# A change to a kernel

A Trainium2 kernel in Tile for eight cores. Each change is traced through the code before it is run; then its result is given, and at the end why.

## The inputs

From the reference program:

~~~python
kernel_name = 'mk_xattn_ffn_d1_seqx_r4_c6ec25'
~~~

The reference program's inputs, by name, type and shape, before any split over the cores:

~~~text
x: bfloat16 [16, 128, 256]
ctx_1024: bfloat16 [16, 128, 256]
L0_xattn_wqg: bfloat16 [256]
L0_xattn_bqg: bfloat16 [256]
L0_xattn_wkg: bfloat16 [256]
L0_xattn_bkg: bfloat16 [256]
L0_xattn_wvg: bfloat16 [256]
L0_xattn_bvg: bfloat16 [256]
L0_xattn_wql: bfloat16 [256]
L0_xattn_bql: bfloat16 [256]
L0_xattn_wkl: bfloat16 [256]
L0_xattn_bkl: bfloat16 [256]
L0_xattn_wvl: bfloat16 [256]
L0_xattn_bvl: bfloat16 [256]
L0_xattn_wp: bfloat16 [256]
L0_xattn_bp: bfloat16 [256]
L0_ffn_gate_w: bfloat16 [256, 8]
L0_ffn_w1: bfloat16 [8, 256, 1024]
L0_ffn_b1: bfloat16 [8, 1024]
L0_ffn_w2: bfloat16 [8, 1024, 256]
L0_ffn_b2: bfloat16 [8, 256]
~~~

## The kernel

This version passes the check below.

~~~python
import concourse.bass as bass
import concourse.tile as tile
from concourse import mybir
from concourse.libnrt import PhysicalAddress, get_dma_mask_from_physical, logical_to_physical_core_id
BF = mybir.dt.bfloat16
F16 = mybir.dt.float16
F32 = mybir.dt.float32
I32 = mybir.dt.int32
ALU = mybir.AluOpType
ACTF = mybir.ActivationFunctionType
AX = mybir.AxisListType
ET = mybir.EngineType
def input_shard_spec():
    ax = ("core_a", "core_b", "hbm")
    return {"x": (ax, None, None), "ctx_1024": (ax, None, None)}
def kernel(tc, ins, outs):
    nc = tc.nc
    P = 128
    x, ctx, out = ins["x"], ins["ctx_1024"], outs[0]
    L = lambda n: ins["L0_xattn_" + n]
    row = lambda ap: ap[:].unsqueeze(0)
    V, A, G, T, S = nc.vector, nc.scalar, nc.gpsimd, nc.tensor, nc.sync
    with (
        tc.sbuf_pool(name="const", bufs=1) as cp,
        tc.sbuf_pool(name="wk", bufs=1) as wp,
        tc.sbuf_pool(name="wgt", bufs=1) as wg,
        tc.sbuf_pool(name="hp", bufs=2) as hp,
        tc.psum_pool(name="pa", bufs=3) as pa,
        tc.psum_pool(name="ph", bufs=3) as ph,
        tc.psum_pool(name="po_", bufs=2) as pp,
        tc.manual_schedule(engines={ET.PE, ET.Activation, ET.DVE, ET.Pool, ET.SP}),
    ):
        def bank(shape, dt, name, pool=None):
            pool = pool or pa
            return pool.tile(shape, dt, name=name, tag="bank")
        xs = wp.tile([P, 2, 256], BF, name="xs")
        cs = wp.tile([P, 2, 256], BF, name="cs")
        wq = cp.tile([P, 2, 256], BF, name="wq")
        krow = cp.tile([P, 2, 2, 256], BF, name="krow")
        brow = cp.tile([P, 2, 256], BF, name="brow")
        vv = cp.tile([5, 256], BF, name="vv")
        wpr = cp.tile([1, 256], BF, name="wpr")
        gw = cp.tile([P, 2, 8], BF, name="gw")
        b1r = cp.tile([64, 128], BF, name="b1r")
        b2r = cp.tile([8, 256], BF, name="b2r")
        w1t = [wg.tile([P, 2, 1024], BF, name=f"w1_{e}") for e in range(8)]
        w2t = [wg.tile([P, 8, 256], BF, name=f"w2_{e}") for e in range(8)]
        def load_w(i):
            e, j = i // 4, i % 4
            if j < 2:
                S.dma_start(out=w1t[e][:, j, :], in_=ins["L0_ffn_w1"][e, j * 128:(j + 1) * 128, :])
            else:
                k = j - 2
                S.dma_start(out=w2t[e][:, 4 * k:4 * k + 4, :], in_=ins["L0_ffn_w2"][e, k * 512:(k + 1) * 512, :].rearrange("(t p) d -> p t d", p=P))
        vrow = lambda i: vv[i:i + 1, :]
        A.preload_act_table_set("natural_log_exp_and_others")
        S.dma_start(out=xs[:], in_=x[:, :, :].rearrange("b n c -> n b c"))
        A.dma_start(out=cs[:], in_=ctx[:, :, :].rearrange("b n c -> n b c"))
        bro = lambda n: row(L(n)).to_broadcast([P, 256])
        S.dma_start(out=krow[:, 0, 0, :], in_=bro("wkg"))
        A.dma_start(out=wq[:, 0, :], in_=bro("wqg"))
        S.dma_start(out=krow[:, 0, 1, :], in_=bro("wkl"))
        A.dma_start(out=wq[:, 1, :], in_=bro("wql"))
        S.dma_start(out=gw[:], in_=ins["L0_ffn_gate_w"][:, :].rearrange("(k p) e -> p k e", p=P))
        S.dma_start(out=wpr[:], in_=row(L("wp")))
        for i, n in ((1, "wvg"), (3, "bvg"), (0, "bp")):
            S.dma_start(out=vrow(i), in_=row(L(n)))
        ident = cp.tile([P, P], BF, name="ident")
        V.memset(ident[:], 0.0)
        G.affine_select(out=ident[:], in_=ident[:], compare_op=ALU.not_equal, fill=1.0, base=0, pattern=[[-1, P]], channel_multiplier=1)
        for i, n in ((0, "bqg"), (1, "bql")):
            G.dma_start(out=brow[:, i, :], in_=bro(n))
        for i, n in ((0, "bkg"), (1, "bkl")):
            G.dma_start(out=krow[:, 1, i, :], in_=bro(n))
        for i, n in ((2, "wvl"), (4, "bvl")):
            G.dma_start(out=vrow(i), in_=row(L(n)))
        for i in range(3):
            load_w(i)
        S.dma_start(out=b1r[:], in_=ins["L0_ffn_b1"][:, :].rearrange("e (t f) -> (e t) f", f=128))
        load_w(3)
        load_w(4)
        S.dma_start(out=b2r[:], in_=ins["L0_ffn_b2"][:, :])
        for i in range(5, 32):
            load_w(i)
        tri = cp.tile([P, P], BF, name="tri")
        ones = cp.tile([P, P], BF, name="ones")
        tie = cp.tile([1, 2, 8], BF, name="tie")
        epsc = cp.tile([P, 1], F32, name="epsc")
        aTb = [wp.tile([P, 4, P], BF, name=f"aTb{b}") for b in range(2)]
        V.memset(ones[:], 1.0)
        V.memset(epsc[:], 1e-5)
        ci = wp.tile([1, 12], I32, name="ci")
        for i, c in enumerate((1, 2, 256)):
            V.memset(ci[0:1, 8 + i:9 + i], c)
        co = wp.tile([1, 8], I32, name="co")
        pre = [wp.tile([P, 2, 12], BF, name=f"pre{i}") for i in range(3)]
        for t in pre:
            V.memset(t[:], 0.0)
        gz = cp.tile([P, 2, 2, 2, 8], BF, name="gz")
        V.memset(gz[:], 0.0)
        for b in range(2):
            V.memset(aTb[b][:], 0.0)
        i64 = cp.tile([P, 64], BF, name="i64")
        ctp = bank([P, 2, 2, 128], BF, "ctp")
        xtp = bank([P, 2, 2, 128], BF, "xtp")
        warm = [bank([P, 4, 128], F32, "warm0")]
        def keep_warm(n):
            for _ in range(n):
                T.matmul(warm[-1][:, 0, :], lhsT=ones[:], rhs=ones[:], start=True, stop=True)
        st = wp.tile([P, 2, 6], F32, name="st")
        mv = wp.tile([P, 2, 2], F32, name="mv")
        rs = wp.tile([P, 2], F32, name="rs")
        q0 = wp.tile([P, 2, 256], BF, name="q0")
        qq = wp.tile([P, 2, 2, 256], BF, name="qq")
        kk = [wp.tile([P, 2, 256], BF, name=f"kk{b}") for b in range(2)]
        gmean = cp.tile([P, 8], F32, name="gmean")
        gwc = cp.tile([P, 2, 8], F32, name="gwc")
        wp2 = cp.tile([P, 2], F32, name="wp2")
        xT = wp.tile([P, 2, 2, 128], BF, name="xT")
        cT = wp.tile([P, 2, 2, 128], BF, name="cT")
        colp = bank([P, 12], F32, "colp", ph)
        for b in range(2):
            V.bn_stats(out=st[:, b, :], in_=xs[:, b, :])
            V.bn_aggr(out=mv[:, b, :], in_=st[:, b, :])
            A.activation(out=rs[:, b:b + 1], in_=mv[:, b, 1:2], func=ACTF.Ln, bias=epsc[:], scale=1.0)
            A.activation(out=rs[:, b:b + 1], in_=rs[:, b:b + 1], func=ACTF.Exp, scale=-0.5)
        def mk_kk(eng, b, g):
            eng.tensor_tensor(out=kk[b][:, g, :], in0=cs[:, b, :], in1=krow[:, 0, g, :], op=ALU.mult)
        def mk_q0(b):
            V.tensor_scalar(out=q0[:, b, :], in0=xs[:, b, :], scalar1=mv[:, b, 0:1], scalar2=rs[:, b:b + 1], op0=ALU.subtract, op1=ALU.mult)
        def mk_qq(b, g):
            V.tensor_tensor(out=qq[:, b, g, :], in0=q0[:, b, :], in1=wq[:, g, :], op=ALU.mult)
        mk_kk(G, 1, 0)
        mk_kk(V, 0, 0)
        mk_q0(0)
        mk_kk(V, 0, 1)
        mk_qq(0, 0)
        mk_qq(0, 1)
        mk_q0(1)
        mk_kk(V, 1, 1)
        mk_qq(1, 0)
        mk_qq(1, 1)
        for h in range(2):
            for b in range(2):
                T.transpose(ctp[:, h, b, :], cs[:, b, h * 128:(h + 1) * 128], ident[:])
        for h in range(2):
            for b in range(2):
                T.transpose(xtp[:, h, b, :], xs[:, b, h * 128:(h + 1) * 128], ident[:])
        A.copy(out=cT[:], in_=ctp[:])
        A.copy(out=xT[:], in_=xtp[:])
        scs = [bank([P, 4, 64], F32, f"sc{b}", ph) for b in range(2)]
        begun = {}
        def sc_mm(b, bq, bk, gs=(0, 1), stop=False):
            for g in gs:
                for p in range(2):
                    for u in range(2):
                        c = p * 128 + u * 64
                        lt = brow[:, g, c:c + 64] if bq else qq[:, b, g, c:c + 64]
                        rt = krow[:, 1, g, c:c + 64] if bk else kk[b][:, g, c:c + 64]
                        T.matmul(scs[b][u * 64:(u + 1) * 64, g * 2 + p, :], lhsT=lt, rhs=rt, start=(b, u) not in begun, stop=(stop and g == 1 and p == 1), skip_group_check=True)
                        begun[b, u] = True
        for b in range(2):
            sc_mm(b, True, True)
        sc_mm(0, True, False)
        for g in range(2):
            sc_mm(0, False, True, (g,))
            sc_mm(0, False, False, (g,), stop=True)
        sc_mm(1, True, False)
        for h in range(2):
            T.matmul(colp[:, 8 + h:9 + h], lhsT=wpr[0:1, h * 128:(h + 1) * 128], rhs=ones[0:1, 0:1], start=True, stop=True)
        for k in range(2):
            T.matmul(colp[:, 0:8], lhsT=ones[:], rhs=gw[:, k, :], start=(k == 0), stop=(k == 1))
        for g in range(2):
            sc_mm(1, False, True, (g,))
            sc_mm(1, False, False, (g,), stop=True)
        colb = bank([P, 2, 6], BF, "colb", pp)
        for h in range(2):
            T.transpose(colb[:, h, 0:5], vv[:, h * 128:(h + 1) * 128], ident[0:5, 0:5])
        mxs = [wp.tile([P, 2, 4], F32, name=f"mx{b}") for b in range(2)]
        def row_max(b):
            V.tensor_reduce(out=mxs[b][:, 0, :], in_=scs[b][:], axis=AX.X, op=ALU.max)
        def neg_max(b):
            V.tensor_scalar(out=mxs[b][:, 1, :], in0=mxs[b][:, 0, :], scalar1=-1.0 / 16.0, scalar2=None, op0=ALU.mult)
        row_max(0)
        V.tensor_scalar(out=gmean[:], in0=colp[:, 0:8], scalar1=1.0 / 256.0, scalar2=None, op0=ALU.mult)
        neg_max(0)
        A.activation(out=wp2[:], in_=colp[:, 8:10], func=ACTF.Copy, scale=2.0)
        V.tensor_tensor(out=gwc[:], in0=gw[:], in1=gmean[:].unsqueeze(1).to_broadcast([P, 2, 8]), op=ALU.subtract)
        G.tensor_tensor(out=i64[:], in0=ident[:, 0:64], in1=ident[:, 64:128], op=ALU.add)
        tiei = cp.tile([1, 2, 8], F32, name="tiei")
        G.iota(tiei[:], pattern=[[0, 2], [1, 8]], base=0, channel_multiplier=0, allow_small_or_imprecise_dtypes=True)
        G.tensor_scalar(out=tie[:], in0=tiei[:], scalar1=-1e-30, scalar2=None, op0=ALU.mult)
        gh = cp.tile([P, 2, 2, 8], BF, name="gh")
        gwp = cp.tile([P, 2, 8], F32, name="gwp")
        gph = cp.tile([P, 2, 2, 8], BF, name="gph")
        G.tensor_copy(out=gh[:, 0, :, :], in_=gwc[:])
        G.tensor_tensor(out=gh[:, 1, :, :], in0=gwc[:], in1=gh[:, 0, :, :], op=ALU.subtract)
        G.tensor_tensor(out=gwp[:], in0=gwc[:], in1=wp2[:].unsqueeze(2).to_broadcast([P, 2, 8]), op=ALU.mult)
        G.tensor_copy(out=gph[:, 0, :, :], in_=gwp[:])
        G.tensor_tensor(out=gph[:, 1, :, :], in0=gwp[:], in1=gph[:, 0, :, :], op=ALU.subtract)
        for u in range(2):
            G.tensor_copy(out=gz[u * 64:(u + 1) * 64, u, :, :, :], in_=gph[u * 64:(u + 1) * 64, :, :, :])
        w64 = cp.tile([P, 2, 64], BF, name="w64")
        for p in range(2):
            A.activation(out=w64[:, p, :], in_=i64[:], func=ACTF.Copy, scale=wp2[:, p:p + 1])
        vT = {(g, h): wp.tile([P, 2, 128], BF, name=f"vT{g}{h}") for g in range(2) for h in range(2)}
        exs = [wp.tile([P, 4, 64], F32, name=f"ex{b}") for b in range(2)]
        sms = [wp.tile([P, 4], F32, name=f"sm{b}") for b in range(2)]
        ats = [wp.tile([P, 4, 64], BF, name=f"at{b}") for b in range(2)]
        rcs = [wp.tile([P, 4], F32, name=f"r{b}") for b in range(2)]
        dif = wp.tile([P, 4, 64], F32, name="dif")
        vcol = cp.tile([P, 2, 6], F32, name="vcol")
        bpc = cp.tile([P, 2], BF, name="bpc")
        def recip(b, js):
            V.reciprocal(out=rcs[b][:, js], in_=sms[b][:, js])
        def norm_a(b, js):
            V.tensor_tensor(out=ats[b][:, js, :], in0=exs[b][:, js, :], in1=rcs[b][:, js].unsqueeze(2).to_broadcast([P, 2, 64]), op=ALU.mult)
        ja, jb = slice(0, 2), slice(2, 4)
        def mk_vT(eng, g, h):
            eng.tensor_scalar(out=vT[g, h][:], in0=cT[:, h, :, :], scalar1=vcol[:, h, 1 + g:2 + g], scalar2=vcol[:, h, 3 + g:4 + g], op0=ALU.mult, op1=ALU.add)
        row_max(1)
        V.tensor_copy(out=vcol[:, :, 0:5], in_=colb[:, :, 0:5])
        V.tensor_tensor(out=dif[:], in0=scs[1][:], in1=mxs[1][:, 0, :].unsqueeze(2).to_broadcast([P, 4, 64]), op=ALU.subtract)
        for j in range(4):
            A.activation(out=exs[0][:, j, :], in_=scs[0][:, j, :], func=ACTF.Exp, scale=1.0 / 16.0, bias=mxs[0][:, 1, j:j + 1], accum_out=sms[0][:, j:j + 1])
        A.activation(out=exs[1][:], in_=dif[:], func=ACTF.Exp, scale=1.0 / 16.0)
        V.tensor_copy(out=bpc[:], in_=colb[:, :, 0])
        recip(0, ja)
        mk_vT(V, 0, 0)
        norm_a(0, ja)
        recip(0, jb)
        mk_vT(V, 1, 0)
        norm_a(0, jb)
        V.tensor_reduce(out=sms[1][:], in_=exs[1][:], axis=AX.X, op=ALU.add)
        recip(1, slice(0, 4))
        norm_a(1, ja)
        norm_a(1, jb)
        mk_vT(G, 0, 1)
        A.activation(out=vT[1, 1][:], in_=cT[:, 1, :, :], func=ACTF.Identity, scale=vcol[:, 1, 2:3], bias=vcol[:, 1, 4:5])
        iotap1 = cp.tile([P, 512], F16, name="iotap1")
        G.affine_select(out=tri[:], in_=ones[:], compare_op=ALU.is_ge, fill=0.0, base=0, pattern=[[1, P]], channel_multiplier=-1)
        G.iota(iotap1[:], pattern=[[1, 512]], base=1, channel_multiplier=0, allow_small_or_imprecise_dtypes=True)
        yT = wp.tile([P, 2, 768], BF, name="yT")
        yl = [wp.tile([P, 2, 256], BF, name=f"yl{i}") for i in range(2)]
        for t in yl:
            G.memset(t[:], 0.0)
        zps = bank([P, 2, 8], F32, "zps", ph)
        T.matmul(zps[:], lhsT=ones[0:1, :], rhs=tie[:], start=True, stop=False, skip_group_check=True)
        for b in range(2):
            for p in range(2):
                for l in range(2):
                    T.matmul(zps[:, b, :], lhsT=xT[:, p, b, :], rhs=gh[:, l, p, :], start=False, stop=False, skip_group_check=True)
                    T.matmul(zps[:, b, :], lhsT=bpc[:, p:p + 1].to_broadcast([P, P]), rhs=gh[:, l, p, :], start=False, stop=False, skip_group_check=True)
        pos = []
        def po_pre(b):
            po = bank([P, 256], F32, f"po{b}", pp)
            T.matmul(po[:], lhsT=ident[:], rhs=xs[:, b, :], start=True, stop=False, skip_group_check=True)
            T.matmul(po[:], lhsT=ones[0:1, :], rhs=vv[0:1, :], start=False, stop=False, skip_group_check=True)
            pos.append(po)
        po_pre(0)
        po_pre(1)
        wps, whi = [None] * 2, [None] * 2
        atps = [[None] * 2 for _ in range(2)]
        def w_mm(b):
            wps[b] = bank([P, 4, 2, 8], F32, f"wps{b}")
            for j in range(4):
                for u in range(2):
                    T.matmul(wps[b][u * 64:(u + 1) * 64, j, :, :], lhsT=ats[b][:, j, :], rhs=gz[:, u, :, j % 2, :], start=(j == 0), stop=(j == 3), skip_group_check=True)
        def tr_mm(b):
            atps[b] = [bank([P, 4, 64], F32, f"atp{b}{u}") for u in range(2)]
            for j in range(4):
                for u in range(2):
                    sl = slice(u * 64, (u + 1) * 64)
                    T.matmul(atps[b][u][sl, j, :], lhsT=ats[b][sl, j, :], rhs=w64[sl, j % 2, :], start=True, stop=True)
        def a_ev(b):
            if b == 0:
                A.copy(out=aTb[b][0:64, :, 0:64], in_=atps[b][0][0:64, :, :])
            else:
                V.tensor_copy(out=aTb[b][0:64, :, 0:64], in_=atps[b][0][0:64, :, :])
            A.copy(out=aTb[b][64:128, :, 64:128], in_=atps[b][1][64:128, :, :])
        def w_ev(b):
            whi[b] = wp.tile([P, 4, 8], BF, name=f"whi{b}")
            with nc.allow_low_precision(reason="sum of two fp32, rounded once"):
                V.tensor_reduce(out=whi[b][:], in_=wps[b][:].rearrange("p j l e -> p j e l"), axis=AX.X, op=ALU.add)
        def z_mm(b):
            for j in range(4):
                g, p = j // 2, j % 2
                T.matmul(zps[:, b, :], lhsT=vT[g, p][:, b, :], rhs=whi[b][:, j, :], start=False, stop=(j == 3), skip_group_check=True)
        def po_mm(b):
            for p in range(2):
                for g in range(2):
                    T.matmul(pos[b][:, p * 128:(p + 1) * 128], lhsT=vT[g, p][:, b, :], rhs=aTb[b][:, g * 2 + p, :], start=False, stop=(p == 1 and g == 1), skip_group_check=True)
        m8 = wp.tile([P, 2, 8], F32, name="m8")
        msk = wp.tile([P, 2, 8], BF, name="msk")
        st2 = wp.tile([P, 2, 6], F32, name="st2")
        mv2 = wp.tile([P, 2, 2], F32, name="mv2")
        rs2 = wp.tile([P, 2], F32, name="rs2")
        nmr = wp.tile([P, 2], F32, name="nmr")
        xn = wp.tile([P, 2, 256], BF, name="xn")
        tr_mm(0)
        w_mm(0)
        a_ev(0)
        w_ev(0)
        tr_mm(1)
        w_mm(1)
        po_mm(0)
        a_ev(1)
        w_ev(1)
        z_mm(0)
        V.bn_stats(out=st2[:, 0, :], in_=pos[0][:])
        po_mm(1)
        z_mm(1)
        V.max(out=m8[:, 0, :], in_=zps[:, 0, :])
        V.bn_aggr(out=mv2[:, 0, :], in_=st2[:, 0, :])
        A.activation(out=rs2[:, 0:1], in_=mv2[:, 0, 1:2], func=ACTF.Ln, bias=epsc[:], scale=1.0)
        A.activation(out=rs2[:, 0:1], in_=rs2[:, 0:1], func=ACTF.Exp, scale=-0.5)
        b1p = bank([P, 64], BF, "b1p", ph)
        T.transpose(b1p[:], b1r[:], ident[0:64, 0:64])
        cum = bank([P, 3, 8], F32, "cum")
        warm.append(bank([P, 4, 128], F32, "warm1"))
        V.bn_stats(out=st2[:, 1, :], in_=pos[1][:])
        V.max(out=m8[:, 1, :], in_=zps[:, 1, :])
        V.bn_aggr(out=mv2[:, 1, :], in_=st2[:, 1, :])
        for b in range(2):
            V.tensor_scalar(out=msk[:, b, :], in0=zps[:, b, :], scalar1=m8[:, b, 1:2], scalar2=None, op0=ALU.is_ge)
        V.scalar_tensor_tensor(out=nmr[:, 0:1], in0=mv2[:, 0, 0:1], scalar=-1.0, in1=rs2[:, 0:1], op0=ALU.mult, op1=ALU.mult)
        keep_warm(4)
        T.matmul(cum[:, 0, :], lhsT=tri[:], rhs=msk[:, 0, :], start=True, stop=False, skip_group_check=True)
        T.matmul(cum[:, 1, :], lhsT=ones[:], rhs=msk[:, 0, :], start=False, stop=False, skip_group_check=True)
        T.matmul(cum[:, 2, :], lhsT=ones[:], rhs=msk[:, 0, :], start=False, stop=False, skip_group_check=True)
        T.matmul(cum[:, 1, :], lhsT=tri[:], rhs=msk[:, 1, :], start=False, stop=False, skip_group_check=True)
        T.matmul(cum[:, 2, :], lhsT=ones[:], rhs=msk[:, 1, :], start=False, stop=True, skip_group_check=True)
        A.activation(out=rs2[:, 1:2], in_=mv2[:, 1, 1:2], func=ACTF.Ln, bias=epsc[:], scale=1.0)
        A.activation(out=rs2[:, 1:2], in_=rs2[:, 1:2], func=ACTF.Exp, scale=-0.5)
        A.activation(out=xn[:, 0, :], in_=pos[0][:], func=ACTF.Identity, scale=rs2[:, 0:1], bias=nmr[:, 0:1])
        b1c = cp.tile([P, 64], F32, name="b1c")
        A.copy(out=b1c[:], in_=b1p[:])
        A.preload_act_table(ACTF.Gelu)
        V.tensor_scalar(out=ci[0:1, 0:8], in0=cum[0:1, 2, :], scalar1=1.0, scalar2=None, op0=ALU.max)
        pos1 = wp.tile([P, 2, 8], F32, name="pos1")
        V.tensor_tensor(out=pos1[:], in0=cum[:, 0:2, :], in1=msk[:], op=ALU.mult)
        prs, xcs = {}, {}
        def mk_pr(e):
            prs[e] = hp.tile([P, 2, 256], BF, name="pr", bufs=5)
            for b in range(2):
                V.tensor_scalar(out=prs[e][:, b, :], in0=iotap1[:, 0:256], scalar1=pos1[:, b, e:e + 1], scalar2=None, op0=ALU.is_equal)
        mk_pr(0)
        V.tensor_scalar(out=xn[:, 1, :], in0=pos[1][:], scalar1=mv2[:, 1, 0:1], scalar2=rs2[:, 1:2], op0=ALU.subtract, op1=ALU.mult)
        t1 = wp.tile([P, 2, 8], F32, name="t1")
        for i in range(3):
            src = msk[:] if i == 0 else pre[i - 1][:, :, 4:12]
            sh = 1 << i
            if i == 0:
                G.tensor_copy(out=pre[2][:, :, 4:12], in_=msk[:])
                G.tensor_tensor(out=pre[0][:, :, 5:12], in0=msk[:, :, 0:7], in1=pre[2][:, :, 3:10], op=ALU.add)
            elif i == 1:
                G.tensor_tensor(out=pre[1][:, :, 4:12], in0=pre[0][:, :, 4:12], in1=pre[0][:, :, 2:10], op=ALU.add)
            else:
                G.tensor_tensor(out=pre[2][:, :, 4:12], in0=pre[1][:, :, 4:12], in1=pre[1][:, :, 0:8], op=ALU.add)
        V.tensor_tensor(out=t1[:], in0=zps[:], in1=m8[:, :, 0:1].to_broadcast([P, 2, 8]), op=ALU.is_ge)
        SR = {}
        for key, eng, et in (("pe", T, ET.PE), ("dve", V, ET.DVE), ("act", A, ET.Activation)):
            _, v = nc.values_load_multi_w_load_instructions(ci[0:1, 0:11], engines=[et], min_val=1, max_val=256,
                                                            skip_runtime_bounds_check_because="counts of 256 tokens, each expert at most once per token")
            r1, r2, r256 = v[8:11]
            un = (r1, r1)
            shp = [[(r1, v[i]), un, un, un] for i in range(8)]
            if key == "dve":
                shp = [[(r1, v[i]), (r256, r2), un, un] for i in range(8)]
            regs = [eng.shape_register(i) for i in range(len(shp))]
            SR[key] = (regs, shp)
        def set_regs(key, eng, groups):
            regs, shp = SR[key]
            for i in groups:
                eng.move_shape(regs[4 * i:4 * i + 4], shp[4 * i:4 * i + 4])
        set_regs("pe", T, (0,))
        set_regs("dve", V, (0, 1))
        set_regs("act", A, (0, 1))
        pe, ac, dv = (SR[k][0] for k in ("pe", "act", "dve"))
        dz = wp.tile([P, 2], F32, name="dz")
        G.tensor_tensor(out=dz[:], in0=m8[:, :, 0], in1=m8[:, :, 1], op=ALU.subtract)
        G.tensor_tensor(out=dz[:], in0=dz[:], in1=rs2[:], op=ALU.mult)
        th = wp.tile([P, 2], F32, name="th")
        A.activation(out=th[:], in_=dz[:], func=ACTF.Tanh, scale=0.5)
        wch = wp.tile([P, 2, 2], F32, name="wch")
        for c in range(2):
            G.tensor_scalar(out=wch[:, :, c], in0=th[:], scalar1=0.5 - c, scalar2=0.5, op0=ALU.mult, op1=ALU.add)
        oh = wp.tile([P, 2, 2, 8], F32, name="oh")
        G.tensor_copy(out=oh[:, :, 0, :], in_=t1[:])
        G.tensor_tensor(out=oh[:, :, 1, :], in0=msk[:], in1=t1[:], op=ALU.subtract)
        gp = bank([P, 3, 8], F32, "gp")
        gs = wp.tile([P, 2, 2], F32, name="gs")
        ogs = wp.tile([P, 2, 2, 8], F32, name="ogs")
        pwb = [wp.tile([P, 512], BF, name=f"pwb{b}") for b in range(2)]
        pwa = [[wp.tile([P, 512], BF, name=f"pwa{b}{c}") for c in range(2)] for b in range(2)]
        comb = wp.tile([P, 2, 8], BF, name="comb")
        ow = wp.tile([P, 2, 2, 8], F32, name="ow")
        offs = []
        def gp_mm():
            for b in range(2):
                T.matmul(gp[:, b, :], lhsT=tri[:], rhs=msk[:, b, :], start=(b == 0), stop=False, skip_group_check=True)
            T.matmul(gp[:, 1, :], lhsT=ones[:], rhs=msk[:, 0, :], start=False, stop=False, skip_group_check=True)
            for j in range(3):
                for b in range(2):
                    T.matmul(gp[:, j, :], lhsT=ones[:], rhs=pre[2][:, b, 4:12], start=False, stop=(j == 2 and b == 1), skip_group_check=True)
        def mk_off():
            V.tensor_scalar(out=co[:], in0=gp[0:1, 2, :], scalar1=512.0, scalar2=None, op0=ALU.min)
            V.tensor_tensor(out=ogs[:], in0=oh[:], in1=gp[:, 0:2, :].unsqueeze(2).to_broadcast([P, 2, 2, 8]), op=ALU.mult)
            for et in (ET.Pool, ET.DVE):
                _, v = nc.values_load_multi_w_load_instructions(co[0:1, :], engines=[et], min_val=0, max_val=512,
                                                                skip_runtime_bounds_check_because="clamped to 512")
                offs.append(v)
            V.tensor_reduce(out=gs[:], in_=ogs[:], axis=AX.X, op=ALU.add)
        def mk_pwa(b, c):
            (V, G)[c].tensor_scalar(out=pwa[b][c][:], in0=iotap1[:], scalar1=gs[:, b, c:c + 1], scalar2=wch[:, b, c:c + 1], op0=ALU.is_equal, op1=ALU.mult)
        def mk_pwb(b):
            V.tensor_tensor(out=pwb[b][:], in0=pwa[b][0][:], in1=pwa[b][1][:], op=ALU.add)
        def mk_comb():
            G.tensor_tensor(out=ow[:], in0=oh[:], in1=wch[:].unsqueeze(3).to_broadcast([P, 2, 2, 8]), op=ALU.mult)
            G.tensor_tensor(out=comb[:], in0=ow[:, :, 0, :], in1=ow[:, :, 1, :], op=ALU.add)
        hTs, pws, ys = {}, {}, {}
        def disp(e):
            xcp = bank([P, 2, 256], F32, "xcp")
            for k in range(2):
                for b in range(2):
                    T.matmul(xcp[:, k, :].shape_from_register(pe[e]), lhsT=xn[:, b, k * 128:(k + 1) * 128], rhs=prs[e][:, b, :].shape_from_register(pe[e]), start=(b == 0), stop=(b == 1))
            xcs[e] = hp.tile([P, 2, 256], BF, name="xc", bufs=3)
            if e == 1:
                mk_pr(2)
            V.tensor_copy(out=xcs[e][:].shape_from_register(dv[e]), in_=xcp[:].shape_from_register(dv[e]))
        def fc1(e, pairs):
            if e not in hTs:
                hTs[e] = hp.tile([P, 8, 256], BF, name="hT")
            for f2 in pairs:
                hb = bank([P, 2, 256], F32, "hb", ph)
                for i in range(2):
                    f = 2 * f2 + i
                    for k in range(2):
                        T.matmul(hb[:, i, :].shape_from_register(pe[e]), lhsT=w1t[e][:, k, f * 128:(f + 1) * 128],
                                 rhs=xcs[e][:, k, :].shape_from_register(pe[e]), start=(k == 0), stop=(k == 1))
                for i in range(2):
                    f = 2 * f2 + i
                    A.activation(out=hTs[e][:, f, :].shape_from_register(ac[e]), in_=hb[:, i, :].shape_from_register(ac[e]), func=ACTF.Gelu,
                                 bias=b1c[:, e * 8 + f:e * 8 + f + 1])
        def fc2(e):
            yb = bank([P, 2, 256], F32, "yb")
            for f in range(8):
                for k in range(2):
                    T.matmul(yb[:, k, :].shape_from_register(pe[e]), lhsT=w2t[e][:, f, k * 128:(k + 1) * 128],
                             rhs=hTs[e][:, f, :].shape_from_register(pe[e]), start=(f == 0 and k == 0), stop=(f == 7), skip_group_check=True)
            V.tensor_copy(out=yl[e % 2][:].shape_from_register(dv[e]), in_=yb[:].shape_from_register(dv[e]))
            eng = G if e < 7 else V
            eng.tensor_copy(out=yT[:, :, bass.ds(offs[eng is V][e], 256)], in_=yl[e % 2][:])
        def ptp(q):
            pt = bank([P, 256], BF, "ptp")
            for b in range(2):
                T.transpose(pt[:, b * 128:(b + 1) * 128], pwb[b][:, q * 128:(q + 1) * 128], ident[:])
            pws[q] = wp.tile([P, 256], BF, name=f"pw{q}")
            V.tensor_copy(out=pws[q][:], in_=pt[:])
        def trans(q):
            yp = bank([P, 256], BF, "yp")
            for k in range(2):
                T.transpose(yp[:, k * 128:(k + 1) * 128], yT[:, k, q * 128:(q + 1) * 128], ident[:])
            ys[q] = wp.tile([P, 256], BF, name=f"y{q}")
            if q % 2 == 0:
                V.tensor_copy(out=ys[q][:], in_=yp[:])
            else:
                A.copy(out=ys[q][:], in_=yp[:])
        def comb_mm(q):
            for b in range(2):
                T.matmul(pos[b][:], lhsT=pws[q][:, b * 128:(b + 1) * 128], rhs=ys[q][:], start=False, stop=(q == 3), skip_group_check=True)
        disp(0)
        mk_pr(1)
        set_regs("pe", T, (1,))
        fc1(0, (0, 1, 2))
        gp_mm()
        mk_off()
        disp(1)
        fc1(0, (3,))
        for e in range(8):
            if e < 7:
                fc1(e + 1, (0, 1, 2))
            if e + 2 < 8:
                disp(e + 2)
            if e < 2:
                for b in range(2):
                    mk_pwa(b, 1 - e)
            if e == 2:
                mk_comb()
                for b in range(2):
                    mk_pwb(b)
            if e < 7:
                fc2(e)
                fc1(e + 1, (3,))
            else:
                trans(0)
                trans(1)
                for b in range(2):
                    T.matmul(pos[b][:], lhsT=cTs[:, b, :], rhs=b2r[:], start=False, stop=False, skip_group_check=True)
                comb_mm(0)
                comb_mm(1)
                fc2(e)
            if e == 0:
                mk_pr(3)
            if 2 < e < 7:
                ptp(e - 3)
            if e == 5:
                cbT = bank([8, 2, 128], BF, "cbT")
                for b in range(2):
                    T.transpose(cbT[:, b, :], comb[:, b, :], ident[:])
                cTs = wp.tile([8, 2, 128], BF, name="cTs")
                V.tensor_copy(out=cTs[:], in_=cbT[:])
            if e + 4 < 8:
                mk_pr(e + 4)
        trans(2)
        trans(3)
        comb_mm(2)
        comb_mm(3)
        mine = wp.tile([P, 2, 256], BF, name="mine")
        groups = ((1, 2), (3, 4), (5, 6), (7,))
        slot = {r: (g, i) for g, rs_ in enumerate(groups) for i, r in enumerate(rs_)}
        every = [wp.tile([P, len(rs_), 512], BF, name=f"every{g}") for g, rs_ in enumerate(groups)]
        V.tensor_copy(out=mine[:, 0, :], in_=pos[0][:])
        A.copy(out=mine[:, 1, :], in_=pos[1][:])
        with tc.collective(replica_groups=[list(range(8))], shared_outs=[t[:] for t in every], sems=len(groups)) as cc:
            for arm in tc.SwitchCoreId([ET.Pool, ET.SP, ET.Activation], n=128):
                r = arm.logical % 8
                phys = [logical_to_physical_core_id(arm.logical - r + i, arm.node_id_4, trn_type="TRN2") for i in range(8)]
                if r == 0:
                    cc.wait_entry_barrier(synchronizes=[t[:] for t in every])
                    for g, rs_ in enumerate(groups):
                        cc.wait_inc(cc.sems[g], sum(bin(get_dma_mask_from_physical(phys[i], phys[0])).count("1") for i in rs_), acquire=[every[g][:]])
                    S.dma_start(out=out[0:2, :, :].rearrange("b n c -> n b c"), in_=mine[:])
                    for g, rs_ in enumerate(groups):
                        (S, A)[g % 2].dma_start(out=out[2 * rs_[0]:2 * rs_[-1] + 2, :, :].rearrange("q n c -> n q c"),
                                                in_=every[g][:].rearrange("p r (b c) -> p (r b) c", b=2))
                else:
                    pa = PhysicalAddress.from_phys(phys[0], node_id=arm.node_id_4)
                    g, i = slot[r]
                    cc.remote_dma(every[g][:, i, :], mine[:].rearrange("p b c -> p (b c)"), remote_sem=cc.sems[g], pid=pa.pnc, routing_id=pa.rid,
                                  dma_engine_mask=get_dma_mask_from_physical(phys[r], phys[0]))
~~~

## The check

Each version is built for the chip and then run in the instruction-level simulator with its race detector on. The run must end, and the outputs must be finite and agree with the reference within bounds. A version can fail by a data race, a semaphore race, a deadlock, NaN or inf, wrong values, a read of memory that it has not written, or a refusal by the build. The simulator fills memory that was never written with NaN and refuses most reads of bytes that still belong to an earlier tile. Tile gives a tile its slot at its first write; tiles of one tag take their slots in the order in which the code first writes them, while other ready work may be reordered; a deadlock over slots is found when the kernel is built.

## Change 1, to the kernel above

~~~diff
--- before.py
+++ after.py
@@ -159,17 +159,20 @@
                         rt = krow[:, 1, g, c:c + 64] if bk else kk[b][:, g, c:c + 64]
                         T.matmul(scs[b][u * 64:(u + 1) * 64, g * 2 + p, :], lhsT=lt, rhs=rt, start=(b, u) not in begun, stop=(stop and g == 1 and p == 1), skip_group_check=True)
                         begun[b, u] = True
-        for b in range(2):
-            sc_mm(b, True, True)
+        a, c = (0,), (1,)
         sc_mm(0, True, False)
-        for g in range(2):
-            sc_mm(0, False, True, (g,))
-            sc_mm(0, False, False, (g,), stop=True)
-        sc_mm(1, True, False)
+        sc_mm(0, True, True, a)
+        sc_mm(0, False, False, a)
+        sc_mm(0, False, True, a)
+        sc_mm(0, False, False, c)
+        sc_mm(0, True, True, c)
+        sc_mm(0, False, True, c, stop=True)
+        sc_mm(1, True, True)
         for h in range(2):
             T.matmul(colp[:, 8 + h:9 + h], lhsT=wpr[0:1, h * 128:(h + 1) * 128], rhs=ones[0:1, 0:1], start=True, stop=True)
         for k in range(2):
             T.matmul(colp[:, 0:8], lhsT=ones[:], rhs=gw[:, k, :], start=(k == 0), stop=(k == 1))
+        sc_mm(1, True, False)
         for g in range(2):
             sc_mm(1, False, True, (g,))
             sc_mm(1, False, False, (g,), stop=True)
@@ -184,7 +187,7 @@
         row_max(0)
         V.tensor_scalar(out=gmean[:], in0=colp[:, 0:8], scalar1=1.0 / 256.0, scalar2=None, op0=ALU.mult)
         neg_max(0)
-        A.activation(out=wp2[:], in_=colp[:, 8:10], func=ACTF.Copy, scale=2.0)
+        V.tensor_scalar(out=wp2[:], in0=colp[:, 8:10], scalar1=2.0, scalar2=None, op0=ALU.mult)
         V.tensor_tensor(out=gwc[:], in0=gw[:], in1=gmean[:].unsqueeze(1).to_broadcast([P, 2, 8]), op=ALU.subtract)
         G.tensor_tensor(out=i64[:], in0=ident[:, 0:64], in1=ident[:, 64:128], op=ALU.add)
         tiei = cp.tile([1, 2, 8], F32, name="tiei")
@@ -202,7 +205,7 @@
             G.tensor_copy(out=gz[u * 64:(u + 1) * 64, u, :, :, :], in_=gph[u * 64:(u + 1) * 64, :, :, :])
         w64 = cp.tile([P, 2, 64], BF, name="w64")
         for p in range(2):
-            A.activation(out=w64[:, p, :], in_=i64[:], func=ACTF.Copy, scale=wp2[:, p:p + 1])
+            G.tensor_scalar(out=w64[:, p, :], in0=i64[:], scalar1=wp2[:, p:p + 1], scalar2=None, op0=ALU.mult)
         vT = {(g, h): wp.tile([P, 2, 128], BF, name=f"vT{g}{h}") for g in range(2) for h in range(2)}
         exs = [wp.tile([P, 4, 64], F32, name=f"ex{b}") for b in range(2)]
         sms = [wp.tile([P, 4], F32, name=f"sm{b}") for b in range(2)]
@@ -220,23 +223,23 @@
             eng.tensor_scalar(out=vT[g, h][:], in0=cT[:, h, :, :], scalar1=vcol[:, h, 1 + g:2 + g], scalar2=vcol[:, h, 3 + g:4 + g], op0=ALU.mult, op1=ALU.add)
         row_max(1)
         V.tensor_copy(out=vcol[:, :, 0:5], in_=colb[:, :, 0:5])
+        recip(0, ja)
         V.tensor_tensor(out=dif[:], in0=scs[1][:], in1=mxs[1][:, 0, :].unsqueeze(2).to_broadcast([P, 4, 64]), op=ALU.subtract)
         for j in range(4):
             A.activation(out=exs[0][:, j, :], in_=scs[0][:, j, :], func=ACTF.Exp, scale=1.0 / 16.0, bias=mxs[0][:, 1, j:j + 1], accum_out=sms[0][:, j:j + 1])
         A.activation(out=exs[1][:], in_=dif[:], func=ACTF.Exp, scale=1.0 / 16.0)
-        V.tensor_copy(out=bpc[:], in_=colb[:, :, 0])
-        recip(0, ja)
-        mk_vT(V, 0, 0)
         norm_a(0, ja)
         recip(0, jb)
-        mk_vT(V, 1, 0)
+        V.tensor_copy(out=bpc[:], in_=colb[:, :, 0])
         norm_a(0, jb)
         V.tensor_reduce(out=sms[1][:], in_=exs[1][:], axis=AX.X, op=ALU.add)
         recip(1, slice(0, 4))
         norm_a(1, ja)
         norm_a(1, jb)
         mk_vT(G, 0, 1)
-        A.activation(out=vT[1, 1][:], in_=cT[:, 1, :, :], func=ACTF.Identity, scale=vcol[:, 1, 2:3], bias=vcol[:, 1, 4:5])
+        mk_vT(G, 1, 0)
+        for g, h in ((1, 1), (0, 0)):
+            A.activation(out=vT[g, h][:], in_=cT[:, h, :, :], func=ACTF.Identity, scale=vcol[:, h, 1 + g:2 + g], bias=vcol[:, h, 3 + g:4 + g])
         iotap1 = cp.tile([P, 512], F16, name="iotap1")
         G.affine_select(out=tri[:], in_=ones[:], compare_op=ALU.is_ge, fill=0.0, base=0, pattern=[[1, P]], channel_multiplier=-1)
         G.iota(iotap1[:], pattern=[[1, 512]], base=1, channel_multiplier=0, allow_small_or_imprecise_dtypes=True)
@@ -245,12 +248,13 @@
         for t in yl:
             G.memset(t[:], 0.0)
         zps = bank([P, 2, 8], F32, "zps", ph)
-        T.matmul(zps[:], lhsT=ones[0:1, :], rhs=tie[:], start=True, stop=False, skip_group_check=True)
-        for b in range(2):
-            for p in range(2):
-                for l in range(2):
-                    T.matmul(zps[:, b, :], lhsT=xT[:, p, b, :], rhs=gh[:, l, p, :], start=False, stop=False, skip_group_check=True)
-                    T.matmul(zps[:, b, :], lhsT=bpc[:, p:p + 1].to_broadcast([P, P]), rhs=gh[:, l, p, :], start=False, stop=False, skip_group_check=True)
+        def z_pre():
+            T.matmul(zps[:], lhsT=ones[0:1, :], rhs=tie[:], start=True, stop=False, skip_group_check=True)
+            for b in range(2):
+                for p in range(2):
+                    for l in range(2):
+                        T.matmul(zps[:, b, :], lhsT=xT[:, p, b, :], rhs=gh[:, l, p, :], start=False, stop=False, skip_group_check=True)
+                        T.matmul(zps[:, b, :], lhsT=bpc[:, p:p + 1].to_broadcast([P, P]), rhs=gh[:, l, p, :], start=False, stop=False, skip_group_check=True)
         pos = []
         def po_pre(b):
             po = bank([P, 256], F32, f"po{b}", pp)
@@ -299,6 +303,7 @@
         xn = wp.tile([P, 2, 256], BF, name="xn")
         tr_mm(0)
         w_mm(0)
+        z_pre()
         a_ev(0)
         w_ev(0)
         tr_mm(1)
@@ -306,23 +311,30 @@
         po_mm(0)
         a_ev(1)
         w_ev(1)
+        A.preload_act_table(ACTF.Gelu)
+        po_mm(1)
         z_mm(0)
-        V.bn_stats(out=st2[:, 0, :], in_=pos[0][:])
-        po_mm(1)
         z_mm(1)
-        V.max(out=m8[:, 0, :], in_=zps[:, 0, :])
-        V.bn_aggr(out=mv2[:, 0, :], in_=st2[:, 0, :])
-        A.activation(out=rs2[:, 0:1], in_=mv2[:, 0, 1:2], func=ACTF.Ln, bias=epsc[:], scale=1.0)
-        A.activation(out=rs2[:, 0:1], in_=rs2[:, 0:1], func=ACTF.Exp, scale=-0.5)
         b1p = bank([P, 64], BF, "b1p", ph)
         T.transpose(b1p[:], b1r[:], ident[0:64, 0:64])
         cum = bank([P, 3, 8], F32, "cum")
         warm.append(bank([P, 4, 128], F32, "warm1"))
+        eps2 = cp.tile([P, 2], F32, name="eps2")
+        nhalf = cp.tile([P, 1], F32, name="nhalf")
+        G.memset(nhalf[:], -0.5)
+        def ln2(b):
+            G.tensor_scalar(out=eps2[:, b:b + 1], in0=mv2[:, b, 1:2], scalar1=1e-5, scalar2=None, op0=ALU.add)
+            G.tensor_tensor(out=rs2[:, b:b + 1], in0=eps2[:, b:b + 1], in1=nhalf[:], op=ALU.pow)
+        V.bn_stats(out=st2[:, 0, :], in_=pos[0][:])
+        V.max(out=m8[:, 0, :], in_=zps[:, 0, :])
+        V.bn_aggr(out=mv2[:, 0, :], in_=st2[:, 0, :])
+        ln2(0)
+        V.max(out=m8[:, 1, :], in_=zps[:, 1, :])
         V.bn_stats(out=st2[:, 1, :], in_=pos[1][:])
-        V.max(out=m8[:, 1, :], in_=zps[:, 1, :])
+        V.tensor_scalar(out=msk[:, 0, :], in0=zps[:, 0, :], scalar1=m8[:, 0, 1:2], scalar2=None, op0=ALU.is_ge)
         V.bn_aggr(out=mv2[:, 1, :], in_=st2[:, 1, :])
-        for b in range(2):
-            V.tensor_scalar(out=msk[:, b, :], in0=zps[:, b, :], scalar1=m8[:, b, 1:2], scalar2=None, op0=ALU.is_ge)
+        ln2(1)
+        V.tensor_scalar(out=msk[:, 1, :], in0=zps[:, 1, :], scalar1=m8[:, 1, 1:2], scalar2=None, op0=ALU.is_ge)
         V.scalar_tensor_tensor(out=nmr[:, 0:1], in0=mv2[:, 0, 0:1], scalar=-1.0, in1=rs2[:, 0:1], op0=ALU.mult, op1=ALU.mult)
         keep_warm(4)
         T.matmul(cum[:, 0, :], lhsT=tri[:], rhs=msk[:, 0, :], start=True, stop=False, skip_group_check=True)
@@ -330,22 +342,20 @@
         T.matmul(cum[:, 2, :], lhsT=ones[:], rhs=msk[:, 0, :], start=False, stop=False, skip_group_check=True)
         T.matmul(cum[:, 1, :], lhsT=tri[:], rhs=msk[:, 1, :], start=False, stop=False, skip_group_check=True)
         T.matmul(cum[:, 2, :], lhsT=ones[:], rhs=msk[:, 1, :], start=False, stop=True, skip_group_check=True)
-        A.activation(out=rs2[:, 1:2], in_=mv2[:, 1, 1:2], func=ACTF.Ln, bias=epsc[:], scale=1.0)
-        A.activation(out=rs2[:, 1:2], in_=rs2[:, 1:2], func=ACTF.Exp, scale=-0.5)
         A.activation(out=xn[:, 0, :], in_=pos[0][:], func=ACTF.Identity, scale=rs2[:, 0:1], bias=nmr[:, 0:1])
         b1c = cp.tile([P, 64], F32, name="b1c")
         A.copy(out=b1c[:], in_=b1p[:])
-        A.preload_act_table(ACTF.Gelu)
+        A.activation(out=xn[:, 1, :], in_=pos[1][:], func=ACTF.Identity, scale=rs2[:, 1:2], bias=nmr[:, 1:2])
         V.tensor_scalar(out=ci[0:1, 0:8], in0=cum[0:1, 2, :], scalar1=1.0, scalar2=None, op0=ALU.max)
         pos1 = wp.tile([P, 2, 8], F32, name="pos1")
         V.tensor_tensor(out=pos1[:], in0=cum[:, 0:2, :], in1=msk[:], op=ALU.mult)
+        V.scalar_tensor_tensor(out=nmr[:, 1:2], in0=mv2[:, 1, 0:1], scalar=-1.0, in1=rs2[:, 1:2], op0=ALU.mult, op1=ALU.mult)
         prs, xcs = {}, {}
         def mk_pr(e):
             prs[e] = hp.tile([P, 2, 256], BF, name="pr", bufs=5)
             for b in range(2):
                 V.tensor_scalar(out=prs[e][:, b, :], in0=iotap1[:, 0:256], scalar1=pos1[:, b, e:e + 1], scalar2=None, op0=ALU.is_equal)
         mk_pr(0)
-        V.tensor_scalar(out=xn[:, 1, :], in0=pos[1][:], scalar1=mv2[:, 1, 0:1], scalar2=rs2[:, 1:2], op0=ALU.subtract, op1=ALU.mult)
         t1 = wp.tile([P, 2, 8], F32, name="t1")
         for i in range(3):
             src = msk[:] if i == 0 else pre[i - 1][:, :, 4:12]
@@ -449,8 +459,16 @@
                     T.matmul(yb[:, k, :].shape_from_register(pe[e]), lhsT=w2t[e][:, f, k * 128:(k + 1) * 128],
                              rhs=hTs[e][:, f, :].shape_from_register(pe[e]), start=(f == 0 and k == 0), stop=(f == 7), skip_group_check=True)
             V.tensor_copy(out=yl[e % 2][:].shape_from_register(dv[e]), in_=yb[:].shape_from_register(dv[e]))
+            if e == 7:
+                trans(0)
+                trans(1)
             eng = G if e < 7 else V
             eng.tensor_copy(out=yT[:, :, bass.ds(offs[eng is V][e], 256)], in_=yl[e % 2][:])
+            if e == 7:
+                for b in range(2):
+                    T.matmul(pos[b][:], lhsT=cTs[:, b, :], rhs=b2r[:], start=False, stop=False, skip_group_check=True)
+                comb_mm(0)
+                comb_mm(1)
         def ptp(q):
             pt = bank([P, 256], BF, "ptp")
             for b in range(2):
@@ -462,7 +480,7 @@
             for k in range(2):
                 T.transpose(yp[:, k * 128:(k + 1) * 128], yT[:, k, q * 128:(q + 1) * 128], ident[:])
             ys[q] = wp.tile([P, 256], BF, name=f"y{q}")
-            if q % 2 == 0:
+            if q == 2:
                 V.tensor_copy(out=ys[q][:], in_=yp[:])
             else:
                 A.copy(out=ys[q][:], in_=yp[:])
@@ -493,12 +511,6 @@
                 fc2(e)
                 fc1(e + 1, (3,))
             else:
-                trans(0)
-                trans(1)
-                for b in range(2):
-                    T.matmul(pos[b][:], lhsT=cTs[:, b, :], rhs=b2r[:], start=False, stop=False, skip_group_check=True)
-                comb_mm(0)
-                comb_mm(1)
                 fc2(e)
             if e == 0:
                 mk_pr(3)
~~~

### Trace

1. The diff, hunk by hunk.
 - Score matmuls: the calls for `scs[0]` and `scs[1]` are reordered (PSUM, pool `ph`); the `colp` matmuls move ahead of `sc_mm(1, True, False)`.
 - `wp2` moves from ACT to DVE (PSUM source `colp[:, 8:10]`).
 - `w64` moves from ACT to Pool.
 - Softmax: `recip(0, ja)` moves above the Exp loop; `bpc` copy moves down; `vT[1,0]` goes to Pool and `vT[0,0]` to ACT.
 - The `zps` preload becomes `z_pre()`, called after `w_mm(0)`.
 - The second layer norm: Gelu table load earlier; `rs2` comes from Pool `pow` through new `eps2` and `nhalf`; `po_mm(1)` precedes `z_mm(0)`; DVE order changes.
 - `xn[:, 1, :]` moves from DVE to ACT, with `bias=nmr[:, 1:2]`; a new write of `nmr[:, 1:2]` is added.
 - `trans(0)`, `trans(1)`, the bias matmul and `comb_mm` move into `fc2(7)`; `ys[0]` is copied on ACT.

2. Score sums: does every term appear once, and does `start` come first? For b=0 the order is (brow, kk) for g=0,1; then (brow, krow) g=0; (qq, kk) g=0; (qq, krow) g=0; (qq, kk) g=1; (brow, krow) g=1; (qq, krow) g=1 with stop. That is four terms for each g. `start=(b, u) not in begun` is true at g=0, p=0, for u=0 and u=1 only. The Trainium skill's PSUM page says that `first_mm` clears the whole bank over the quadrants written, here 64 partitions each, so later columns overwrite on first touch and then add. For b=1 the four terms are TT, TF, FT, FF. Sound.

3. `wp2` and `w64`: DVE may read PSUM, and `wp2` is SBUF F32. Pool reads `i64` and `wp2`, both SBUF, and `wp2` is written above. `tr_mm` reads `w64` after it in the code. Closed.

4. The softmax hunk. Who writes `sms[0][:, 0:2]` before `recip(0, ja)`?
 The reader is `V.reciprocal(out=rcs[b][:, js], in_=sms[b][:, js])` with b=0 and js=0:2.
 The tile comes from `sms = [wp.tile([P, 4], F32, name=f"sm{b}") for b in range(2)]`, which writes nothing.
 The only writer for b=0 is `accum_out=sms[0][:, j:j + 1]` in the loop `for j in range(4)`.
 After the change the DVE sequence is `row_max(1)`, `vcol` copy, `recip(0, ja)`, `dif`; the Exp loop follows in the code. At the point where `recip(0, ja)` is recorded, no memset, reduce or activation has named `sms[0]`.

5. Could dependency tracking still place the reciprocal after the Exps? Tile builds its edges from the access history in the order the code issues instructions. A read recorded first and a write recorded later give a write-after-read edge: Exp j=0 and j=1 wait for the reciprocal. No read-after-write edge exists, and no later call repeats `recip(0, ja)`: what remains is `recip(0, jb)` and `recip(1, slice(0, 4))`. So the reciprocal cannot see the sums on any schedule. DVE order is also held by `tc.manual_schedule`, which names `ET.DVE`.

6. What the read returns: pool `wk` has `bufs=1` and the name `sm0` is its own, so no earlier tile of that tag has filled it, and at the read the tile has not even had its first write. The bytes were never written, so the simulator holds NaN there. Consequence if it ran on: `rcs[0][:, 0:2]` is NaN, `norm_a(0, ja)` puts NaN in `ats[0][:, 0:2, :]`, and `tr_mm(0)` and `w_mm(0)` spread it. The first event is the read itself.

7. `bpc`, `vT`: `bpc` is copied from `colb` before `z_pre` reads it. `vT[1,0]` on Pool reads `cT` and `vcol`, both SBUF; `vT[0,0]` on ACT likewise. All precede `po_mm` and `z_mm`. Closed.

8. `zps` placement: `ph` has three slots; first writes come as `sc0`, `sc1`, `colp` now (after the reorder `sc1` still precedes `colp`), then `zps`, then `b1p`. `zps` reuses a slot whose readers are DVE instructions earlier in the code. `z_pre` writes with `start=True` before `z_mm`. No cycle appears.

9. Layer norm: `nhalf` is memset on Pool before `ln2(0)`; `eps2[:, b]` is written before the `pow` that reads it, and `mv2` before that. Whether Pool accepts `ALU.pow` in `tensor_tensor` the Trainium skill does not say; no verdict rests on it.

10. `xn[:, 1, :]`: who writes `nmr[:, 1:2]` before it? The ACT instruction `A.activation(out=xn[:, 1, :], ..., bias=nmr[:, 1:2])` stands above `V.scalar_tensor_tensor(out=nmr[:, 1:2], ...)`. The earlier DVE line writes only `nmr[:, 0:1]`. So column 1 is unwritten when recorded as read: a second fault of the same kind, again with only a write-after-read edge. Had it run on, all of batch 1's `xn` would be NaN.

11. `fc2(7)`: first writes of tag `bank` in `pa` are now `yb`, `yp`, `yp`, three slots, each evacuated by DVE or ACT. `trans` and `comb_mm` are defined before the call runs, and `cTs` is set at e=5. `trans(0)` and `trans(1)` read `yT` columns 0 to 255 before expert 7's dynamic write, the same order of access as earlier. Closed.

12. Weighing. Two reads precede their only writers: `sms[0][:, 0:2]` on DVE and `nmr[:, 1:2]` on ACT. Both are certain on every schedule, since the recorded order makes the writer wait for the reader. The `sms` read comes first. NaN in the output would only be its consequence, and the edges order the pairs, so neither is a race. The forecast is a read of memory never written.

Verdict before the run: it reads memory that it has not written, or goes out of bounds (chance of passing: 3 in 100).

### Result

The version read memory that it had not written, or went out of bounds.

~~~text
concourse.bass_interp.WorkerFailure: Worker process crashed during simulation: 1 (exit code 1), 2 (exit code 1), 3 (exit code 1), 4 (exit code 1), 5 (exit code 1), 6 (exit code 1), 7 (exit code 1), 8 (exit code 1)
Worker 1 raised RuntimeError: Attempt to read data for sbuf tensor sm0_371 (id: 71) accessed memory that's uninitialized
(The other workers' errors are in this exception's `raised`, and on stderr.)
~~~

## Trying a fix

Step 4 found this fault: `sm0_371` is `sms[0]`, read uninitialized by the hoisted `recip(0, ja)`. Step 10 found its sibling, `nmr[:, 1:2]`. The repair must record each reader after its writer: the reciprocal below the Exp loop, and the `xn[:, 1, :]` activation below the `nmr[:, 1:2]` write.

~~~diff
--- before.py
+++ after.py
@@ -224,9 +224,9 @@
         row_max(1)
         V.tensor_copy(out=vcol[:, :, 0:5], in_=colb[:, :, 0:5])
-        recip(0, ja)
         V.tensor_tensor(out=dif[:], in0=scs[1][:], in1=mxs[1][:, 0, :].unsqueeze(2).to_broadcast([P, 4, 64]), op=ALU.subtract)
         for j in range(4):
             A.activation(out=exs[0][:, j, :], in_=scs[0][:, j, :], func=ACTF.Exp, scale=1.0 / 16.0, bias=mxs[0][:, 1, j:j + 1], accum_out=sms[0][:, j:j + 1])
         A.activation(out=exs[1][:], in_=dif[:], func=ACTF.Exp, scale=1.0 / 16.0)
+        recip(0, ja)
         norm_a(0, ja)
         recip(0, jb)
@@ -346,9 +346,9 @@
         b1c = cp.tile([P, 64], F32, name="b1c")
         A.copy(out=b1c[:], in_=b1p[:])
-        A.activation(out=xn[:, 1, :], in_=pos[1][:], func=ACTF.Identity, scale=rs2[:, 1:2], bias=nmr[:, 1:2])
         V.tensor_scalar(out=ci[0:1, 0:8], in0=cum[0:1, 2, :], scalar1=1.0, scalar2=None, op0=ALU.max)
         pos1 = wp.tile([P, 2, 8], F32, name="pos1")
         V.tensor_tensor(out=pos1[:], in0=cum[:, 0:2, :], in1=msk[:], op=ALU.mult)
         V.scalar_tensor_tensor(out=nmr[:, 1:2], in0=mv2[:, 1, 0:1], scalar=-1.0, in1=rs2[:, 1:2], op0=ALU.mult, op1=ALU.mult)
+        A.activation(out=xn[:, 1, :], in_=pos[1][:], func=ACTF.Identity, scale=rs2[:, 1:2], bias=nmr[:, 1:2])
         prs, xcs = {}, {}
         def mk_pr(e):
~~~

Both reads now get read-after-write edges. DVE issues `dif` before it waits for the Exps, so ACT's `exs[1]` activation cannot form a cycle with the reciprocal. The `xn` activation still precedes `disp(0)`, and no ACT instruction is overtaken. No tile or PSUM slot is added. What remains is a fault the crash hid, chiefly the Pool `pow` in values; the build has already accepted it, so a pass is likely. Chance of passing: 88 in 100.

The patched version passed the check.

The run confirms that the patched version passes in the simulator; it was not run on a chip. The patch cures both misordered reads. It gives up only the hoist of `recip(0, ja)` above `dif`; lifting the Exp loop above that call would have kept it. The forecast's reason about a cycle is looser than the code: ACT runs that loop before `exs[1]` in either place. No run tested the `nmr` hunk alone.

## Why change 1 failed

The rule comes from the code's order: dependencies follow the order in which accesses are traced, so a read traced before the only write gets a write-after-read edge and the writer waits for the reader. Before the change, the reciprocal stood below the Exp loop, and that order protected it.

A chip would be harmed too (not run): the reciprocal would take whatever bytes lay there, and `norm_a(0, ja)` would scale half of batch 0's attention by their reciprocals.

The trace in hindsight. The forecast was right, and steps 4 and 5 decided it. Step 5 also leans on what `tc.manual_schedule` does, which is not printed; the write-after-read edge carries the finding without it. The read in step 10 is real in the code, but the failing run stopped before it could show it, and the patched version mends it untested on its own. Step 9's doubt over `ALU.pow` on Pool is settled for the build and the simulator, since the patched version keeps that line and passes.

To carry over. When a change moves or adds a consumer or a producer, check that every value the consumer reads has its producer, on whichever engine and an `accum_out=` included, traced above it. Tile orders a read traced first before the later write and does not supply the missing value.
